# A change to a kernel

A Trainium2 kernel in Tile. Each change is traced through the code before it is run; then its result is given, and at the end why.

## The inputs

From the reference program:

~~~python
kernel_name = 'mk_adaln_d1_jaxref_r4_0a29e5'
_drawn_inputs = setup_inputs
def setup_inputs(seed: int=0):
    np.random.seed(seed)
    _w = jnp.asarray
    def _L0_attn_setup():
        import jax, jax.numpy as jnp
        import numpy as np
        B, C, L = (64, 128, 1024)
        key = jax.random.key(seed)
        x = jax.random.normal(key, (B, C, L), dtype=jnp.float32)
        return {'x': x}
    _L0_attn_in = _L0_attn_setup()
    def _L0_ffn_setup():
        import jax, jax.numpy as jnp
        import numpy as np
        D_MODEL = 1024
        D_FF = 2752
        key = jax.random.key(seed)
        k1, k2, k3, k4 = jax.random.split(key, 4)
        x = jax.random.normal(k1, (2, 512, D_MODEL), dtype=jnp.float32)
        W_gate = jax.random.normal(k2, (D_FF, D_MODEL), dtype=jnp.float32) * D_MODEL ** (-0.5)
        W_up = jax.random.normal(k3, (D_FF, D_MODEL), dtype=jnp.float32) * D_MODEL ** (-0.5)
        W_down = jax.random.normal(k4, (D_MODEL, D_FF), dtype=jnp.float32) * D_FF ** (-0.5)
        return {'x': x, 'W_gate': W_gate, 'W_up': W_up, 'W_down': W_down}
    _L0_ffn_in = _L0_ffn_setup()
    _L0_c = _w((lambda *s: np.random.randn(*s).astype(np.float32) * 0.05)(2, 1024))
    _L0_wmod = _w((lambda *s: np.random.randn(*s).astype(np.float32) * 0.05)(1024, 6 * 1024) * 1024 ** (-0.5))
    _d = {'L0_attn_x': _L0_attn_in['x'], 'L0_ffn_W_gate': _L0_ffn_in['W_gate'], 'L0_ffn_W_up': _L0_ffn_in['W_up'], 'L0_ffn_W_down': _L0_ffn_in['W_down'], 'L0_c': _L0_c, 'L0_wmod': _L0_wmod}
    _x0 = _d['L0_attn_x']
    _d['L0_attn_x'] = jax.random.normal(jax.random.fold_in(jax.random.key(seed), 1), (2, 2048, 1024), dtype=_x0.dtype)
    del _x0
    return _d
def setup_inputs(seed=0):
    import zlib
    import numpy as np
    out = dict(_drawn_inputs(seed))
    spreads = {}
    factors = {}
    for name, (base, spread) in spreads.items():
        noise = np.random.default_rng([zlib.crc32(name.encode()), seed]).standard_normal(out[name].shape)
        drawn = base * np.exp(spread * noise) if base else spread * noise
        out[name] = jnp.asarray(drawn.astype(out[name].dtype))
    for name, factor in factors.items():
        out[name] = (out[name] * factor).astype(out[name].dtype)
    return out
~~~

## The kernel

This version passes the check below. Parts that the changes do not touch are left out, as marked.

~~~python
from contextlib import ExitStack
import concourse.bass as bass
import concourse.tile as tile
from concourse import bass_isa, mybir
from concourse._compat import with_exitstack
F32 = mybir.dt.float32
F16 = mybir.dt.float16
I32 = mybir.dt.int32
AF = mybir.ActivationFunctionType
ALU = mybir.AluOpType
AX = mybir.AxisListType
PSUM = bass.MemoryType.PSUM
DRAM = bass.MemoryType.DRAM
P = 128
D = 1024
KB = D // P
# ... lines 17 to 19 left out
NF = FF // P
FT = FF - NF * P
NP = NF // 2
KD = 20
KH = KD // 2
TU = 256
NU = NTOK // TU
# ... lines 27 to 29 left out
GU_STEPS = (("X", 1), ("Y", 6), ("Z", 5), ("X", 2), ("Y", 7), ("Z", 3), ("Y", 4))
DN_STEPS = (("X", 1), ("Z", 5), ("Y", 6), ("X", 2), ("Y", 7), ("Z", 3), ("Y", 4))
# ... lines 32 to 34 left out
def adaln_kernel(ctx, tc, x, xT, wgp, wg20, wgl, wd, wd20, wd21, wmod, cT, out, nunits=NU):
    nc = tc.nc
    V, S, G, T, Q = nc.vector, nc.scalar, nc.gpsimd, nc.tensor, nc.sync
    const = ctx.enter_context(tc.tile_pool(name="const", bufs=1))
    small = ctx.enter_context(tc.tile_pool(name="small", bufs=2))
    tmp = ctx.enter_context(tc.tile_pool(name="tmp", bufs=2))
    evp = ctx.enter_context(tc.tile_pool(name="evp", bufs=2))
    wp = ctx.enter_context(tc.tile_pool(name="wp", bufs=5))
    dr = ctx.enter_context(tc.tile_pool(name="dr", bufs=1, space=DRAM))
    ps = ctx.enter_context(tc.tile_pool(name="ps", bufs=2, space=PSUM))
    def ct(shape, name, dt=F32):
        return const.tile(shape, dt, tag=name, name=name)
    big = ct([P, 3, KB * 2 * TU], "big")
    hbt = ct([P, 8 * 4 * TU], "hbt")
    H = ct([P, NF + 1, 2, TU], "H")
    rot = ct([P, 2 * KH * TU], "rot")
    mix = ct([P, 4 * D + 3 * 2 * TU], "mix")
    wt = mix[:, 0:2 * D].bitcast(F16).rearrange("p (a b c d) -> p a b c d", a=2, b=2, c=KB)
    hp = mix[:, 2 * D:3 * D].bitcast(F16).rearrange("p (a b c) -> p a b c", a=2, b=2)
# ... lines 54 to 57 left out
    zt = big[:, 2].rearrange("p (k n c) -> p k n c", k=KB, n=2)
    flat = lambda t: t.rearrange("p a b -> p (a b)")
    def et_tile(tag):
        i = ets[tag].pop(0)
        ets[tag].append(i)
        return mix[:, 3 * D + i * 2 * TU:3 * D + (i + 1) * 2 * TU].rearrange("p (n c) -> p n c", n=2)
    def xtile(u):
        return big[:, u % 2].rearrange("p (k n c) -> p k n c", k=KB, n=2)
    ident = ct([P, P], "ident")
    index = tmp.tile([P, P], F32, tag="acc", name="index", bufs=1)
    V.memset(index[:, 0:1], 0.0)
    one = ct([P, 1], "one")
    V.memset(one, 1.0)
    for n in (1, 2, 4, 8, 16, 32, 64):
        V.tensor_single_scalar(index[:, n:2 * n], index[:, 0:n], float(n), ALU.add)
    at_p = ps.tile([P, 1], F32, tag="st", name="at_p")
    T.matmul(at_p, index[0:1, :], one[0:1], start=True, stop=True)
    V.tensor_copy(one, at_p)
    V.tensor_scalar(ident, index, one, None, ALU.is_equal)
    ones = ct([P, P], "ones")
    V.memset(ones, 1.0 / D)
    pick = ct([P, 34], "pick")
    V.memset(pick, 0.0)
    V.memset(pick[:, 2:3], 1.0 / D)
    epst = ct([P, 1], "epst")
    V.memset(epst, EPS)
    mark = {}
    def laid_out(col):
        pa = ps.tile([P, P], F32, tag="st", name="pa")
        T.matmul(pa, col.broadcast_to([P, P]), ident, start=True, stop=True)
        return pa
    def largest(pa):
        a = small.tile([P, 1], F32, tag="p2a", name="p2a")
        V.tensor_reduce(a, pa, AX.X, ALU.max)
        return a
    def bound(col):
        b = small.tile([P, 1], F32, tag="p2b", name="p2b")
# ... lines 95 to 101 stand in the diff
        V.tensor_single_scalar(inv.bitcast(I32), c, 0x1A000000, ALU.add)
    def pow2_from_sumsq(col, s, inv):
        pow2_end(laid_out(bound(col)), s, inv)
    def sumsq(src, col):
        n = src.shape[-1] * (src.shape[-2] if src.ndim > 2 else 1)
        j = evp.tile([P, D], BF16, tag="junk", name="junk", bufs=1) if n <= D else mix[:, 4 * D:].bitcast(BF16)
        p = src.shape[0]
        jv = j[0:p, 0:n]
        if src.ndim > 2:
            jv = jv.rearrange("p (a b) -> p a b", a=src.shape[1])
        S.activation(jv, src, AF.Square, accum_out=col)
    def rsqrt(dst, v, shape, pool, tag):
        s = pool.tile(shape, F32, tag=tag, name=tag + "s")
        S.activation(s, v, AF.Sqrt, bias=epst)
        n = shape[-1]
        for o in range(0, n, P):
            V.reciprocal(dst[:, o:min(n, o + P)], s[:, o:min(n, o + P)])
        V.scalar_tensor_tensor(s, v, EPS, dst, ALU.add, ALU.mult)
        V.scalar_tensor_tensor(s, s, -0.5, dst, ALU.mult, ALU.mult)
        V.scalar_tensor_tensor(dst, s, 1.5, dst, ALU.add, ALU.mult)
    def high(dst_hi, src, s, on_pool):
        if on_pool:
            G.tensor_scalar(dst_hi, src, s, 0.0, ALU.mult, ALU.add)
        else:
            mark["hi"] = S.activation(dst_hi, src, AF.Copy, scale=s)
    def split(dst_hi, dst_lo, src, s, on_pool=False):
        high(dst_hi, src, s, on_pool)
        return V.scalar_tensor_tensor(dst_lo, src, s, dst_hi, ALU.mult, ALU.subtract)
    csT = ct([P, KB, 32], "csT")
    V.memset(csT, 0.0)
    craw = small.tile([P, KB, 2], F32, tag="craw", name="craw", bufs=1)
    Q.dma_start(craw, cT)
    S.activation(csT[:, :, 0:2], craw, AF.Silu)
    sel = ct([P, 2, 2], "sel")
    iv4 = ident.rearrange("p (a h c) -> p a h c", a=2, h=2)[:, :, :, 0:2]
# ... lines 137 to 142 left out
    slots = [H[:, 4 * i:4 * i + 4].rearrange("p (k a) n c -> p k (a n c)", k=2) for i in range(5)]
    slots_x = [hbt[:, i * 2 * D:(i + 1) * 2 * D].rearrange("p (k c) -> p k c", k=2) for i in range(4)]
    slots.insert(3, mix[:, 0:2 * D].rearrange("p (k c) -> p k c", k=2))
    last_load = [None]
    def mod_load(j, kk, slots):
        wm = slots[kk % len(slots)]
        last_load[0] = Q.dma_start(wm, wmod[2 * kk * P:(2 * kk + 2) * P, j * D:(j + 1) * D].rearrange("(k p) e -> p k e", p=P))
        return wm
    def mod_mul(pm, kk, wm):
        for i in range(2):
            for h in range(2):
                o = 32 * (2 * i + h)
                last = T.matmul(pm[o:o + 32], csT[:, 2 * kk + i], wm[:, i, h * 512:(h + 1) * 512],
                                start=kk == 0, stop=kk == KB // 2 - 1, skip_group_check=True)
        return last
    def mod_row(j, pm, E=S):
        row = evp.tile([P, 512], F32, tag="ev", name=f"row{j}", bufs=3)
        S.copy(row, pm) if E is S else E.tensor_copy(row, pm)
# ... lines 161 to 178 left out
    def mod_section(j, slots, tag):
        pm = ps.tile([P, 512], F32, tag=tag, name=f"pm{j}")
        for kk in range(KB // 2):
            mod_mul(pm, kk, mod_load(j, kk, slots))
            yield
        mod_end(j, pm, tag)
    def gate(g):
        sg = small.tile([P, KB, 2], F32, tag="sg", name="sg")
        V.tensor_scalar(sg, g, 0.0, -0.5, ALU.is_ge, ALU.add)
        ab = small.tile([P, KB, 2], F32, tag="ab", name="ab")
        V.tensor_scalar(ab.bitcast(I32), g.bitcast(I32), 0x7FFFFFFF, None, ALU.bitwise_and)
        V.scalar_tensor_tensor(g, ab, 0.5, sg, ALU.max, ALU.mult)
    hpf = mix[:, 2 * D:3 * D]
    xnat = [t.rearrange("p (c e) -> p c e", c=2) for r in (hbt, big[:, 1], rot)
            for t in (r[:, i * 2 * D:(i + 1) * 2 * D] for i in range(r.shape[-1] // (2 * D)))]
    stat = dr.tile([NU, 2, 2, TU], F32, tag="stat", name="stat")
# ... lines 195 to 212 left out
    def stats(s, n):
# ... lines 214 to 216 left out
        for c in range(NC):
            st = small.tile([P, 2, 6], F32, tag="bst", name="bst")
# ... lines 219 to 236 left out
    def z_of(E, s, n, c):
        src, dst = x_tiles(s)[n][:, c], z_tiles(s)[n][:, c]
        r, nb = toks[:, s, 0, n, c:c + 1], nbs[:, s % 2, n, c:c + 1]
        if E is S:
# ... lines 241 to 250 left out
    def x_turn(src, k):
        pz = ps.tile([P, 2, NC, P], F32, tag="Z", name="pz")
# ... lines 253 to 256 left out
    def x_turned(dst, k, pz, E):
        d = dst[:, k].rearrange("p n (c t) -> p n c t", c=NC)
        S.copy(d, pz) if E is S else V.tensor_copy(d, pz)
    def add(s, i, g, src):
        for h in range(2):
            mark["sums", s] = T.matmul(sums_ps[32 * (g + h):32 * (g + h) + 32], pick[:, 2 - i:34 - i],
                                       src[:, h * 512:(h + 1) * 512], start=s == 0 and i == 0 and src is first_z[g // 2],
                                       stop=s == NU - 1, skip_group_check=True)
    first_z = [z_first[n][:, 0] for n in range(2)]
    def square(s, n, c):
        zq = wp.tile([P, 2 * KH * P], F16, tag="w", name="zq").bitcast(F32)[:, 0:D]
# ... lines 268 to 289 left out
    def x_step(s, between):
# ... lines 291 to 297 left out
        z_of(G, s, 1, 0)
        for n in range(2):
            z_of(S, s, n, 1)
        for c in range(NC):
            G.tensor_tensor(zz_at[c], z[c][0], z[c][1], ALU.mult)
# ... lines 303 to 305 left out
        zq.append(square(s, 1, 0))
# ... lines 307 to 311 left out
        if s == NU - 2:
            pzs.extend(x_turn(z_first, k) for k in (TURNED, TURNED + 1))
# ... lines 314 to 323 left out
    s_gu = ct([P, NP + 2], "s_gu")
    s_wd = ct([P, 1], "s_wd")
    inv_gu = ct([P, NP + 2], "inv_gu")
    inv_f = ct([P, NP + 2], "inv_f")
    inv_wd = ct([P, 5], "inv_wd")
    AS_IS = range(0, NP, 2)
    PAIRS = {1: list(range(NP + 1)), 2: [p ^ 1 for p in range(NP)] + [NP]}
    BUILT = {1: [p for p in PAIRS[1] if p not in AS_IS], 2: list(AS_IS)}
    dgu = {(p, i): dr.tile([P, 2 * min(2, NF - 2 * p) * 4 * P], F16, tag=f"dgu{p}_{i}", name=f"dgu{p}_{i}")
           for p in range(NP + 1) for i in range(0 if p in AS_IS else 1, 8)}
# ... lines 334 to 338 left out
    def gu_src(p):
        return wgp[p] if p < NP else wg20
    ORDER = [i for _, i in GU_STEPS]
    BLOCKS = (1, 2, 0, 4)
    PLAIN = {1: 0, 2: 1, 4: 3}
    AHEAD0, AHEAD1 = 3, 4
    def scale_of(sq, s, inv):
        c = small.tile([P, 1], F32, tag="sqc", name="sqc")
        V.tensor_reduce(c, sq, AX.X, ALU.max)
        pow2_from_sumsq(c, s, inv)
    def combine(q, i):
        a11, a12, a21, a22 = q
        if i == 6:
            V.tensor_tensor(a21, a11, a21, ALU.subtract)
            V.tensor_tensor(a22, a22, a21, ALU.subtract)
        if i == 5:
            V.tensor_tensor(a11, a22, a11, ALU.add)
        if i == 3:
            V.tensor_tensor(a12, a12, a22, ALU.subtract)
        return {3: a12, 5: a11, 6: a22, 7: a21}[i]
    class Pair:
        def __init__(self, p, slots, base=None):
            self.p, self.n, self.base = p, min(2, NF - 2 * p) * 4 * P, base
            self.q = four(base, self.n) if slots is None else [t[:, 0:self.n] for t in slots]
            self.s = s_gu[:, p:p + 1]
            self.sq = small.tile([P, 4 if base is None else 2], F32, tag="sqp", name="sqp", bufs=3)
            self.w = {}
        def load(self, blocks=(0, 2, 3, 1)):
            for i in blocks:
                mark["load"] = Q.dma_start(self.q[i], gu_src(self.p)[:, i])
        def sums(self, i):
            sumsq(self.q[i], self.sq[:, i:i + 1])
        def sums_of_two(self, i):
            sumsq(self.base[:, 2 * i * self.n:2 * (i + 1) * self.n], self.sq[:, i:i + 1])
        def scale_start(self):
            c = small.tile([P, 1], F32, tag="sqc", name="sqc")
            V.tensor_reduce(c, self.sq, AX.X, ALU.max)
            return bound(c)
        def scale_end(self, pa):
# ... lines 378 to 388 stand in the diff
            high(w[:, 0:self.n], self.q[i], self.s, on_pool)
        def low(self, i):
            w = self.w[i]
            V.scalar_tensor_tensor(w[:, self.n:], self.q[i], self.s, w[:, 0:self.n], ALU.mult, ALU.subtract)
        def store(self, i, w):
            if i != 2 or self.p in AS_IS:
                Q.dma_start(dgu[self.p, BLOCKS[i]], w)
        def operand(self, i):
            w = self.w[i] = wtile(2 * self.n, "wo")
            split(w[:, 0:self.n], w[:, self.n:], combine(self.q, i), self.s)
            Q.dma_start(dgu[self.p, i], w)
    class Stream:
        def __init__(self, u):
            self.items = [(p, i) for p in PAIRS[u] for i in (range(4) if self.as_is(u, p) else ORDER)]
            self.u, self.to_build, self.w, self.n, self.src = u, list(BUILT[u]), {}, 0, {}
            self.at = 0
        @staticmethod
        def as_is(u, p):
            return u == 1 and p in AS_IS
        def next_source(self):
            if self.to_build:
                p = self.to_build.pop(0)
                self.src[p] = Pair(p, ring(self.n))
                self.n += 1
                self.src[p].load()
        def make(self, k):
            while self.at <= min(k, len(self.items) - 1):
                p, i = self.items[self.at]
                self.at += 1
                if p in BUILT[self.u] and i not in PLAIN:
                    self.src[p].operand(i)
                    self.w[p, i] = self.src[p].w.pop(i)
                    if i == 3:
                        self.next_source()
                else:
                    w = self.w[p, i] = wtile(2 * min(2, NF - 2 * p) * 4 * P, "wo")
                    Q.dma_start(w, dgu[p, BLOCKS[i] if self.as_is(self.u, p) else i])
    NXT = 3
    FROM, EVERY = 8, {1: 2, 2: 2}
    spare = hbt[:, KB * 2 * TU:]
    def four(base, n=D):
# ... lines 430 to 436 stand in the diff
        return [at(4 * p + j) for j in (0, 3, 1, 2)]
    class Down:
        def __init__(self):
            n = self.n = KH * P
            self.q = [rot[:, i * n:(i + 1) * n] for i in range(4)]
            self.place = [spare[:, i * n:(i + 1) * n].bitcast(F16).rearrange("p (g h c) -> p g h c", g=2, h=2)
                          for i in range(3)]
            self.at = 0
        def load(self, m, blocks):
            for i in blocks:
                Q.dma_start(self.q[i], wd[m][:, i])
        def sums(self, i):
            if i == 0:
                self.sq = small.tile([P, 2], F32, tag="sqd", name="sqd")
            sumsq(rot[:, 2 * i * self.n:2 * (i + 1) * self.n], self.sq[:, i:i + 1])
        def scale_start(self):
# ... lines 453 to 460 stand in the diff
                self.at += 1
                src = self.q[{3: 1, 5: 0, 6: 3, 7: 2, **PLAIN}[i]]
                split(w[:, :, 0], w[:, :, 1], src.rearrange("p (g c) -> p g c", g=2), s_wd)
                Q.dma_start(dwd[m, i], w.rearrange("p g h c -> p (g h c)"))
    def prep_wd_last():
        r, r1 = [spare[:, i * D:(i + 1) * D] for i in range(2)]
        V.memset(r1, 0.0)
        Q.dma_start(r, wd20)
        Q.dma_start(r1[0:FT], wd21)
        yield
        sq = small.tile([P, 2], F32, tag="sqt", name="sqt")
        for i, rr in enumerate((r, r1)):
            sumsq(rr, sq[:, i:i + 1])
        s = small.tile([P, 1], F32, tag="s_wl", name="s_wl", bufs=1)
        scale_of(sq, s, inv_wd[:, 4:5])
        V.tensor_scalar(gbt, mods[5], inv_wd[:, 4:5], None, ALU.mult)
        yield
        for i, rr in enumerate((r, r1)):
            ww = wt[:, i].rearrange("p h m c -> p h (m c)")
            split(ww[:, 0], ww[:, 1], rr, s)
        S.copy(wt[FT:P, 1, 0], wt[0:FT, 1, 0])
        yield
    class LeftOver:
        r = hpf
        def load(self):
            Q.dma_start(self.r, wgl)
        def sums(self):
            self.sq = small.tile([P, 1], F32, tag="sq1", name="sq1")
# ... lines 489 to 497 stand in the diff
            Q.dma_start(dgl, w)
    def mod_b_shift():
        mx = small.tile([P, 1], F32, tag="mx1", name="mx1", bufs=1)
        V.tensor_reduce(mx, mods[3].rearrange("p k n -> p (k n)"), AX.X, ALU.max, apply_absolute_value=True)
        V.tensor_single_scalar(mx, mx, 1e-15, ALU.max)
        return mx
    def mod_b_start(mx1):
        mx = small.tile([P, 1], F32, tag="mx", name="mx")
        V.tensor_reduce(mx, mods[4].rearrange("p k n -> p (k n)"), AX.X, ALU.max, apply_absolute_value=True)
        V.scalar_tensor_tensor(mx, mx, 33.0, mx1, ALU.mult, ALU.add)
        return laid_out(mx)
    def mod_b_end(pa):
        ma = largest(pa)
        pe = small.tile([P, 1], F32, tag="mpe", name="mpe")
        V.tensor_scalar(pe.bitcast(I32), ma.bitcast(I32), 0x7F800000, None, ALU.bitwise_and)
        r = small.tile([P, 1], F32, tag="p2r", name="p2r")
        V.reciprocal(r, pe)
        for n, src in (("b1", mods[4]), ("sb", mods[3])):
            mods[n] = ct([P, KB, 2], n + "s")
            V.tensor_scalar(mods[n], src, r, KSC, ALU.mult, ALU.mult)
        inv_h = mods["inv_h"] = ct([P, 1], "inv_h")
        V.tensor_single_scalar(inv_h, pe, 1.0 / KSC, ALU.mult)
    alpha = ct([P, 2, 2, KB], "alpha")
    beta = ct([P, 2, KB], "beta")
    def prep(u):
        xt, z = xtile(u), zt
        def load(q):
            Q.dma_start(xt[:, q:q + 2].rearrange("p k n c -> p (k n c)"), xT[u][:, q * 2 * TU:(q + 2) * 2 * TU])
        load(0)
        Q.dma_start(bct, stat[u].partition_broadcast(P))
        E = V
        nb = [bct[:, i].rearrange("p n c -> p (n c)") for i in range(2)]
        f3 = lambda t: t.rearrange("p k n c -> p k (n c)")
        zf, xf = f3(z), f3(xt)
        for q in range(0, KB, 2):
            if q + 2 < KB:
                load(q + 2)
# ... lines 535 to 538 left out
        new_acc = lambda: tmp.tile([P, 2 * TU], F32, tag="acc", name="acc", bufs=1)
        def total(acc, name):
            t = tmp.tile([P, 2 * TU], F32, tag="o", name=name, bufs=3)
            G.partition_all_reduce(t, acc, P, bass_isa.ReduceOp.add)
            S.activation(t, t, AF.Copy, scale=1.0 / D)
            return t
        acc = new_acc()
        for q in range(KB):
            o = tmp.tile([P, 2, TU], F32, tag="o", name="o", bufs=3)
# ... lines 548 to 558 left out
        for q in range(KB):
# ... lines 560 to 562 left out
            else:
                sq = tmp.tile([P, 2 * TU], F32, tag="o", name="sq", bufs=3)
# ... lines 565 to 582 left out
    class Second:
# ... lines 584 to 587 left out
        def stat(self):
            Q.dma_start(bct, stat[1].partition_broadcast(P))
        def load(self, q):
            Q.dma_start(self.x[:, q:q + 2].rearrange("p k n c -> p (k n c)"), xT[1][:, q * 2 * TU:(q + 2) * 2 * TU])
        def z(self, ks):
            nb = [bct[:, i].rearrange("p n c -> p (n c)") for i in range(2)]
            for k in ks:
                V.tensor_tensor(self.zf[:, k], self.xf[:, k], nb[1], ALU.add)
                V.tensor_tensor(self.zf[:, k], self.zf[:, k], nb[0], ALU.mult)
        def y_start(self, qs):
            for q in qs:
                o = self.o[q] = tmp.tile([P, 2, TU], F32, tag="o", name="o", bufs=3)
                for n in range(2):
                    S.activation(o[:, n], zt[:, q, 0], AF.Identity, scale=alpha[:, n, 0, q:q + 1], bias=beta[:, n, q:q + 1])
        def y_end(self, qs):
            for q in qs:
                o = self.o.pop(q)
# ... lines 605 to 607 left out
                if q == 0:
                    self.acc = tmp.tile([P, 2 * TU], F32, tag="acc", name="acc", bufs=1)
                else:
                    V.tensor_tensor(self.acc, self.xf[:, 0] if q == 1 else self.acc, self.xf[:, q], ALU.add)
        def total(self, name):
            t = self.t = tmp.tile([P, 2 * TU], F32, tag="r2", name=name)
            G.partition_all_reduce(t, self.acc, P, bass_isa.ReduceOp.add)
        def mean(self):
            S.activation(self.t, self.t, AF.Copy, scale=1.0 / D)
        def dev(self, qs):
            for q in qs:
                V.tensor_tensor(self.zf[:, q], self.xf[:, q], self.t, ALU.subtract)
            for q in qs:
                if q == 0:
                    sq = self.acc = tmp.tile([P, 2 * TU], F32, tag="acc", name="acc", bufs=1)
                else:
                    sq = self.o[q] = tmp.tile([P, 2 * TU], F32, tag="o", name="sq", bufs=3)
                S.activation(sq, self.zf[:, q], AF.Square)
        def add(self, qs):
            for q in qs:
                V.tensor_tensor(self.acc, self.acc, self.o.pop(q), ALU.add)
        def root(self):
            self.s = tmp.tile([P, 2 * TU], F32, tag="o", name="rs", bufs=3)
# ... lines 631 to 649 left out
    def first_y(between):
# ... lines 651 to 653 left out
        out_tile = lambda: tmp.tile([P, 2, TU], F32, tag="o", name="o", bufs=3)
        ahead = {2: out_tile()}
        for q in ahead:
            for n in range(2):
                G.tensor_scalar(ahead[q][:, n], zt[:, q, 0], alpha[:, n, 0, q:q + 1], beta[:, n, q:q + 1], ALU.mult, ALU.add)
        for q in range(KB):
            on_pool = q not in (1, 4, 7)
            if q in ahead:
                po = o = ahead[q]
            else:
                po = ps.tile([P, 2, TU], F32, tag="XY"[q % 2], name="po")
                o = out_tile() if on_pool else po
# ... lines 666 to 669 left out
            (G if on_pool else V).tensor_tensor(x0[:, q], o, x0[:, q], ALU.add)
# ... lines 671 to 674 left out
        mean = evp.tile([P, 512], F32, tag="ev", name="mean", bufs=3)[:, 0:P]
# ... lines 676 to 684 left out
    def first_dev(pm, between):
        nb = 2 * TU // P
        pv = ps.tile([P, P], F32, tag="st", name="pvar")
        for q in range(KB):
            V.tensor_tensor(zf0[:, q], xf0[:, q], pm, ALU.subtract)
            sq = (evp.tile([P, 2, TU], F32, tag="ev", name="sqe", bufs=3).rearrange("p n c -> p (n c)") if q % 2 else
                  tmp.tile([P, 2 * TU], F32, tag="o", name="sq", bufs=3))
            if q in (1, 3, 5):
                G.tensor_tensor(sq, zf0[:, q], zf0[:, q], ALU.mult)
# ... lines 694 to 739 left out
    def gu_plain(p, tick, asq):
        nf = min(2, NF - 2 * p)
        inv = inv_f[:, p:p + 1]
        pt = {(m, f): ps.tile([P, 2, TU], F32, tag="XYZ"[(4 * p + 2 * m + f) % 3], name=f"g{m}{f}")
              for m in range(2) for f in range(nf)}
        for at, i in enumerate((0, 2, 1, 3) if p == 0 else range(4)):
            m, kh = i // 2, i % 2
            w = pairs[p].w.pop(i).rearrange("p (h f k c) -> p h f k c", h=2, f=nf, k=4)
# ... lines 748 to 754 left out
            if kh and m == 0:
                for f in range(nf):
                    pt["s", f] = evp.tile([P, 2, TU], F32, tag="ev", name="silp", bufs=3)
                late.append(lambda: [S.activation(pt["s", f], pt[0, f], AF.Silu, scale=inv) for f in range(nf)])
            if kh and m == 1:
                late.append(lambda: [V.scalar_tensor_tensor(H[:, 2 * p + f], pt[1, f], inv, pt["s", f], ALU.mult, ALU.mult)
                                     for f in range(nf)])
                late.append(lambda: sumsq(H[:, 2 * p:2 * p + nf].rearrange("p f n c -> p (f n c)"), asq[:, p:p + 1]))
            tick(at)
    def gu_as_is(p, ws, asq, tick):
        inv = inv_f[:, p:p + 1]
        pt = {(m, f): ps.tile([P, 2, TU], F32, tag="XYZ"[(4 * p + 2 * m + f) % 3], name=f"g{m}{f}")
              for m in range(2) for f in range(2)}
        for i in range(4):
# ... lines 769 to 777 left out
            if kh:
                for f in range(2):
                    if m == 0:
                        sil = evp.tile([P, 2, TU], F32, tag="ev", name="silp", bufs=3)
                        S.activation(sil, pt[m, f], AF.Silu, scale=inv)
                        pt["s", f] = sil
                    else:
                        mark["pair", p] = V.scalar_tensor_tensor(H[:, 2 * p + f], pt[m, f], inv, pt["s", f], ALU.mult, ALU.mult)
# ... lines 786 to 791 left out
    def gu_pair(u, p, ws, asq, tick):
# ... lines 793 to 795 left out
        inv = inv_f[:, p:p + 1]
        et = lambda tag: (evp.tile([P, 2, TU], F32, tag=tag, name=tag, bufs=3) if tag == "ev" else et_tile(tag))[:, 0:nf]
        seen = set()
        for si, (a, i) in enumerate(GU_STEPS):
# ... lines 800 to 812 left out
            if si == 2:
                e5 = et("e5")
                S.copy(e5, pt["Z"])
            if si == 3:
                sl = et("sil")
                S.activation(sl, pt["X"], AF.Silu, scale=inv)
# ... lines 819 to 822 left out
            if si == 5:
                V.tensor_tensor(u2, pt["Z"], u2, ALU.add)
                sr = et("sil")
                S.activation(sr, u2, AF.Silu, scale=inv)
                V.scalar_tensor_tensor(H[:, 2 * p:2 * p + nf, 1], c22, inv, sr, ALU.mult, ALU.mult)
            if si == 6:
                c21 = et("ev")
                V.tensor_tensor(c21, pt["Y"], e1, ALU.add)
                mark["pair", p] = V.scalar_tensor_tensor(H[:, 2 * p:2 * p + nf, 0], c21, inv, sl, ALU.mult, ALU.mult)
            tick(si)
        sumsq(H[:, 2 * p:2 * p + nf].rearrange("p f n c -> p (f n c)"), asq[:, p:p + 1])
    def gu_left_over(u, w, asq, between=lambda: None):
# ... lines 835 to 844 left out
        inv = inv_f[:, NP + 1:NP + 2]
        sl = et_tile("sil")
        up = evp.tile([P, 2, TU], F32, tag="ev", name="up", bufs=3)
        S.activation(sl[0:FT], pl[0:FT], AF.Silu, scale=inv[0:FT])
        S.activation(up[0:FT], pl[FT:P], AF.Copy, scale=inv[FT:P])
        V.memset(asq[:, NP + 1:NP + 2], 0.0)
        V.tensor_tensor(H[0:FT, NF], up[0:FT], sl[0:FT], ALU.mult)
        sumsq(H[0:FT, NF].rearrange("p n c -> p (n c)"), asq[0:FT, NP + 1:NP + 2])
    def unit(u, side, nxt):
        xt = xtile(u)
        asq = small.tile([P, NP + 2], F32, tag="asq", name="asq")
        sc = [small.tile([P, 1], F32, tag=f"sA{i}", name=f"sA{i}") for i in range(2)]
        iv = [small.tile([P, 1], F32, tag=f"iA{i}", name=f"iA{i}") for i in range(2)]
        def close_scale(i, lo, hi):
            c = small.tile([P, 1], F32, tag="cm", name="cm")
# ... lines 860 to 864 left out
        def right_dn(si):
            i = DN_STEPS[si][1]
            dst = rot16[:, si % 2]
            for lo, hi in CH:
# ... lines 869 to 878 left out
                mark["lo", si] = split(dst[:, 0, lo:hi], dst[:, 1, lo:hi], src, sc[0])
                mark["hi", si] = mark["hi"]
        wd_last = prep_wd_last()
        taken, before = 0, None
        for p in PAIRS.get(u, range(NP + 1)):
# ... lines 884 to 890 left out
            elif u in streams:
                st = streams[u]
                def tick(si):
# ... lines 894 to 896 left out
                    if taken > FROM and taken % EVERY[u] == 0:
                        with tc.issue_after(mark["pair", before].ins), tc.issue_after(mark["load"].ins):
                            run_gen(side)
                ws = lambda i: st.w.pop((p, i))
# ... lines 901 to 915 left out
            if p == NP - 1 and u not in (0, 2) or u == 2 and p == NP - 2:
                close_scale(0, 0, NP)
        if u == 0:
            gu_left_over(u, left.w, asq, between=beside_left_over)
            in_text.close()
            in_order.close()
            side = second.rest()
        else:
            w = wtile(2 * D, "wl")
# ... lines 925 to 927 left out
        close_scale(1, NP, NP + 2)
        if u == 0:
            for m in range(KB):
                V.tensor_scalar(gbw[:, m], mods[5][:, m], inv_wd[:, m % 4:m % 4 + 1], None, ALU.mult)
            next(wd_last)
        cA = small.tile([P, KB, 2], F32, tag="cA", name="cA")
        cB = small.tile([P, KB, 2], F32, tag="cB", name="cB")
# ... lines 935 to 942 left out
        for si, (a, i) in enumerate(DN_STEPS):
            if si + 1 < 7:
                right_dn(si + 1)
            else:
                for f in range(2):
                    n = FT if f else P
                    split(hp[0:n, f, 0], hp[0:n, f, 1], H[0:n, KD + f].rearrange("p n c -> p (n c)"), sc[1][0:n])
                S.copy(hp[FT:P, 1, 0], hp[0:FT, 1, 1])
            for mm in range(4):
                h, j = mm // 2, mm % 2
                w = wtile(2 * KH * P, f"wd{i}_{mm}")
# ... lines 954 to 960 left out
            for h in range(2):
                for to in TO[si]:
                    for j in range(2):
                        add_to(a, h, j, 2 * h + j + 4 * (to[0] == "2"), int(to[1] == "2"))
            if u == 0 and si < 2:
                next(wd_last)
                if si == 0:
                    V.tensor_scalar(cB, gbt, iv[1], None, ALU.mult)
            if nxt is not None:
                if si < 4:
                    for _ in range(4):
                        run_gen(side)
                if si == 3:
                    for _ in side:
                        pass
                if si >= 4:
                    with tc.issue_after(mark["lo", NXT].ins), tc.issue_after(mark["hi", NXT].ins):
                        run_gen(nxt)
                        run_gen(nxt)
        if u + 1 in BUILT and nxt is not None:
            st = streams[u + 1] = Stream(u + 1)
            st.next_source()
            st.make(AHEAD1)
        for m in range(KB):
            pB = ps.tile([P, 2 * TU], F32, tag="XZ"[m % 2], name="pB")
            for i, (k, wa, ha, n) in enumerate(LAST):
                T.matmul(pB, wt[0:n, k, wa, m, :], hp[0:n, k, ha, :], start=i == 0, stop=i == len(LAST) - 1)
            for n in range(2):
                V.scalar_tensor_tensor(xt[:, m, n], pB[:, n * TU:(n + 1) * TU], cB[:, m, n:n + 1], xt[:, m, n],
                                       ALU.mult, ALU.add)
            if nxt is None and m > 3:
                Q.dma_start(out[u][:, m:m + 1], xt[:, m:m + 1].rearrange("p m n c -> p m (n c)"))
            elif m % 2:
                Q.dma_start(out[u][:, m - 1:m + 1], xt[:, m - 1:m + 1].rearrange("p m n c -> p m (n c)"))
    def first_tick(i):
# ... lines 996 to 1064 stand in the diff
            if t - t0 == 3:
                down.sums(0)
# ... lines 1067 to 1075 stand in the diff
                combine(down.q, 6)
            if t - t0 == 8:
                combine(down.q, 5)
                down.operands(m, (6, 5))
# ... lines 1080 to 1098 stand in the diff
            second.root()
            second.r = tmp.tile([P, 2 * TU], F32, tag="r2", name="r2")
# ... lines 1101 to 1137 stand in the diff
    streams = {}
    bounds = {}
    pairs = {0: Pair(0, four(H[:, 12:20].rearrange("p a n c -> p (a n c)")))}
    in_order = ExitStack()
    in_order.enter_context(tc.manual_schedule(engines={mybir.EngineType.SP}))
    in_text = ExitStack()
    in_text.enter_context(tc.manual_schedule(engines={getattr(mybir.EngineType, e) for e in ENGINES}))
    for g in range(4):
        x_load(g)
    w0, w1 = [mod_load(0, kk, slots[0:4]) for kk in range(2)], []
    stats(0, 0)
    stats(0, 1)
    for k in range(KB):
        x_turned(xtile(0), k, x_turn(x_tiles(0), k), S)
    root(0)
    pms, rows, pts = {}, {}, {}
    def steps_of(j, ws, kks):
        if 0 in kks:
            pms[j] = ps.tile([P, 512], F32, tag="st" if j in (0, 1, 5) else "Z", name=f"pm{j}")
        for kk in kks:
            mod_mul(pms[j], kk, ws[kk])
    def row_of(j, E=S):
        rows[j] = mod_row(j, pms[j], E)
    def turn_of(j):
        pts[j] = mod_turn(j, rows[j], "st" if j in (0, 1, 5) else "Z")
    for g in range(NU - 1):
        def between():
            if g == 2:
                steps_of(0, w0, (2, 3))
            if g == 5:
                steps_of(1, w1, (0, 1))
        x_step(g, between)
        if g + 4 < NU:
            x_load(g + 4)
        if g == 0:
            w0 += [mod_load(0, kk, slots[0:4]) for kk in (2, 3)]
        if g == 1:
            steps_of(0, w0, (0, 1))
        if g in (2, 3):
            w1 += [mod_load(1, kk, slots[0:4]) for kk in (2 * g - 4, 2 * g - 3)]
# ... lines 1178 to 1181 left out
    w2 = [mod_load(2, kk, slots_x) for kk in range(4)]
    last_step(NU - 1, lambda: steps_of(1, w1, (2, 3)))
    w3 = [mod_load(3, kk, slots[0:4]) for kk in range(4)]
# ... lines 1185 to 1188 left out
    steps_of(2, w2, (0, 1))
# ... lines 1190 to 1209 left out
    row = evp.tile([P, 512], F32, tag="ev", name="srow", bufs=3)
    S.copy(row, sums_ps)
    dummy = small.tile([P, 1], F32, tag="dum", name="dum", bufs=1)
# ... lines 1213 to 1215 left out
    steps_of(2, w2, (2, 3))
    w4 = [mod_load(4, kk, slots_x) for kk in range(4)]
    hk = lambda t: t.rearrange("p (h b) -> p b h", h=2)
    for i, (t, f) in enumerate(((Sz[:, :, 0], a1[:, :, 0]), (Sz[:, :, 1], a1[:, :, 1]), (Zz[:, 0, 0], aa[:, 0, 0]),
                                (Zz[:, 1, 1], aa[:, 1, 1]), (Zz[:, 0, 1], aa[:, 0, 1]), (Zz[:, 1, 0], aa[:, 1, 0]))):
        j = min(i, 4)
        V.scalar_tensor_tensor(hk(t), pq[:, :, 2 * j:2 * j + 2], float(D), hk(f), ALU.mult, ALU.mult)
# ... lines 1223 to 1237 left out
    pairs[0].load()
# ... lines 1239 to 1249 left out
    pairs[1] = Pair(1, four(rot))
    pairs[1].load()
    last_of_text = Q.dma_start(stat.rearrange("s w n (c p) -> (s w n c) p", p=P), rows_at)
    pairs[2] = Pair(2, None, PLACE[2])
    pairs[2].load()
    def in_y(q):
        if q in (1, 2, 4, 5):
            steps_of(3, w3, [(1, 2, 4, 5).index(q)])
# ... lines 1258 to 1260 left out
    steps_of(4, w4, (0, 1))
    def in_dev(q):
# ... lines 1263 to 1265 left out
        if q in (3, 5):
            steps_of(4, w4, [2 + q // 4])
    pv = first_dev(pm, in_dev)
    rs = evp.tile([P, 512], F32, tag="ev", name="rs", bufs=3)[:, 0:P]
# ... lines 1270 to 1289 left out
    bounds[0] = pairs[0].scale_start()
    pp = laid_out(bounds[0])
    warm(2)
    first_h2(pr, (2,))
    pairs[0].scale_end(pp)
    pairs[0].high(0, True)
    first_h2(pr, (3,))
    pairs[0].inv()
# ... lines 1298 to 1310 left out
    bounds[1] = pairs[1].scale_start()
# ... lines 1312 to 1316 left out
def layouts(L0_attn_x, L0_ffn_W_gate, L0_ffn_W_up, L0_ffn_W_down, L0_c, L0_wmod):
    import numpy as np
    A = np.ascontiguousarray
# ... lines 1320 to 1323 left out
    down = np.asarray(L0_ffn_W_down)
    wm = np.stack([w[:n].reshape(NF, P, 2, 4, P).transpose(0, 4, 2, 3, 1) for w in (gate, up)], axis=2)
    wgp = A(wm[:2 * NP].reshape(NP, 2, P, 4, 4 * P).transpose(0, 2, 3, 1, 4).reshape(NP, P, 4, 8 * P))
    wg20 = A(wm[2 * NP].reshape(P, 4, 4 * P))
    wgl = A(np.concatenate([w[n:].reshape(FT, KB, P).transpose(2, 1, 0) for w in (gate, up)], axis=2).reshape(P, D))
    dT = down.T
    d6 = dT[:KD * P].reshape(2, KH, P, 2, 4, P).transpose(4, 2, 3, 0, 1, 5)
    return dict(
# ... lines 1332 to 1336 left out
        wd=A(d6.reshape(4, P, 4, KH * P)),
        wd20=A(dT[KD * P:n].reshape(P, D)),
        wd21=A(dT[n:].reshape(FT, D)),
# ... lines 1340 to 1342 left out
def kernel(**inputs):
# ... lines 1344 to 1357 left out
    return np.ascontiguousarray(o.reshape(2, NTOK, D))
~~~

## The check

Each version is built for the chip and then run in the instruction-level simulator with its race detector on. The run must end, and the outputs must be finite and agree with the reference within bounds. A version can fail by a data race, a semaphore race, a deadlock, NaN or inf, wrong values, a read of memory that it has not written, or a refusal by the build. The simulator fills memory that was never written with NaN and refuses most reads of bytes that still belong to an earlier tile. Tile gives a tile its slot at its first write; tiles of one tag take their slots in the order in which the code first writes them, while other ready work may be reordered; a deadlock over slots is found when the kernel is built.

## Change 1, to the kernel above

~~~diff
--- before.py
+++ after.py
@@ -95,7 +95,12 @@
         V.tensor_scalar(b, col, 1e-30, 1e38, ALU.max, ALU.min)
         return b
     def pow2_end(pa, s, inv):
-        a = largest(pa)
+        pow2_of(largest(pa), s, inv)
+    def top(col):
+        a = small.tile([P, 1], F32, tag="p2g", name="p2g", bufs=3)
+        G.partition_all_reduce(a, col, P, bass_isa.ReduceOp.max)
+        return a
+    def pow2_of(a, s, inv):
         c = small.tile([P, 1], I32, tag="p2c", name="p2c")
         V.tensor_scalar(c, a.bitcast(I32), 1, 0x7F800000, ALU.logical_shift_right, ALU.bitwise_and)
         V.tensor_scalar(s.bitcast(I32), c, -1.0, float(0x65000000), ALU.mult, ALU.add)
@@ -378,11 +383,13 @@
             pow2_end(pa, self.s, inv_gu[:, self.p:self.p + 1])
         def scale(self):
             self.scale_end(laid_out(self.scale_start()))
+        def scale_of_top(self, a):
+            pow2_of(a, self.s, inv_gu[:, self.p:self.p + 1])
         def inv(self):
             V.tensor_scalar(inv_f[:, self.p:self.p + 1], inv_gu[:, self.p:self.p + 1], mods["inv_h"], None, ALU.mult)
         def block(self, i):
             w = self.w[i] = wtile(2 * self.n, "wq")
-            split(w[:, 0:self.n], w[:, self.n:], self.q[i], self.s, on_pool=i % 2 == 1)
+            split(w[:, 0:self.n], w[:, self.n:], self.q[i], self.s, on_pool=i == 3 or i == 1 and self.p == 1)
             self.store(i, w)
         def high(self, i, on_pool):
             w = self.w[i] = wtile(2 * self.n, "wq")
@@ -430,7 +437,7 @@
         return [base[:, i * n:(i + 1) * n] for i in range(4)]
     Hf = H.rearrange("p a n c -> p (a n c)")
     HT = 2 * TU
-    PLACE = {2: big[:, 1], 3: big[:, 2], 4: Hf[:, 12 * HT:20 * HT], 5: mix[:, 0:4 * D], 6: Hf[:, 12 * HT:20 * HT],
+    PLACE = {2: spare, 3: mix[:, 0:4 * D], 4: Hf[:, 12 * HT:20 * HT], 5: mix[:, 0:4 * D], 6: Hf[:, 12 * HT:20 * HT],
              7: mix[:, 0:4 * D], 8: Hf[:, 14 * HT:22 * HT], 9: mix[:, 0:4 * D], 10: Hf[:, 18 * HT:22 * HT]}
     def ring(p):
         at = lambda j: rot[:, j % 6 * D:(j % 6 + 1) * D] if j % 6 < 5 else hpf
@@ -453,8 +460,8 @@
             c = small.tile([P, 1], F32, tag="sqc", name="sqc")
             V.tensor_reduce(c, self.sq, AX.X, ALU.max)
             return bound(c)
-        def scale_end(self, m, pa):
-            pow2_end(pa, s_wd, inv_wd[:, m:m + 1])
+        def scale_of_top(self, m, a):
+            pow2_of(a, s_wd, inv_wd[:, m:m + 1])
         def operands(self, m, ids):
             for i in ids:
                 w = self.place[self.at % 3]
@@ -489,9 +496,9 @@
             sumsq(self.r, self.sq)
         def scale_start(self):
             return bound(self.sq)
-        def operand(self, pa):
+        def operand(self, a):
             s = small.tile([P, 1], F32, tag="swl", name="swl")
-            pow2_end(pa, s, inv_gu[:, NP + 1:NP + 2])
+            pow2_of(a, s, inv_gu[:, NP + 1:NP + 2])
             V.tensor_scalar(inv_f[:, NP + 1:NP + 2], inv_gu[:, NP + 1:NP + 2], mods["inv_h"], None, ALU.mult)
             w = self.w = wtile(2 * D, "wl0")
             split(w[:, 0:D], w[:, D:], self.r, s)
@@ -996,69 +1003,74 @@
         if i == 0:
             for b in (0, 2, 1, 3):
                 pairs[0].store(b, first_w[b])
+            second.stat()
+            for k in range(0, KB, 2):
+                second.load(k)
+        if i == 1:
+            w5.extend(mod_load(5, kk, slots[4:6]) for kk in range(2))
         if i == 2:
             pairs[1].scale_end(laid_out(bounds[1]))
             pairs[1].inv()
             for b in range(2):
                 pairs[1].block(b)
             late.pop(0)()
-            w5.extend(mod_load(5, kk, slots_x[2:4]) for kk in range(2))
+            pairs[3] = Pair(3, None, PLACE[3])
+            pairs[3].load(range(4))
         if i == 3:
             for b in range(2, 4):
                 pairs[1].block(b)
-            pairs[3] = Pair(3, None, PLACE[3])
-            pairs[3].load(range(4))
             for b in range(2):
                 pairs[2].sums_of_two(b)
     T_WD = {9 * m + 4: m for m in range(4)}
-    LOADS = {(1, 4 * (q - 3) + b + 1): (q, b) for q in (4, 5, 6, 7, 9) for b in range(4)}
-    LOADS.update({(1, 21): (8, 3), (1, 22): (8, 0), (1, 23): (8, 1), (1, 24): (8, 2), (1, 31): (10, 0), (2, 31): (10, 1),
-                  (1, 32): (10, 2), (2, 32): (10, 3)})
-    Y0 = {17: (0,), 18: (1,), 23: (2, 3), 24: (4, 5), 25: (6,), 26: (7,)}
-    Y1 = {18: (0,), 23: (1,), 24: (2, 3), 25: (4, 5), 26: (6,), 27: (7,)}
-    DEV = {32: (0, 1), 33: (2, 3), 34: (4,), 35: (5,), 36: (6, 7)}
-    ADD = {33: (1,), 34: (2, 3), 35: (4,), 36: (5,), 37: (6, 7)}
+    LOADS = {}
+    SUMS = {4 * q - 7 + b + (q == 4): (q, b) for q in range(3, NP + 1) for b in range(2)}
+    for q in (5, 6, 7, 9):
+        LOADS.update({4 * (q - 3) + b + 1: (q, (b,)) for b in range(4)})
+    LOADS.update({8: (4, (0, 1)), 21: (8, (3,)), 22: (8, (0,)), 23: (8, (1,)), 24: (8, (2,)),
+                  31: (10, (0, 1)), 32: (10, (2, 3))})
+    Z = {4: (0, 1), 5: (2, 3), 6: (4, 5), 7: (6, 7)}
+    Y0 = {7: (0,), 8: (1,), 9: (2,), 14: (3,), 15: (4,), 16: (5,), 17: (6,), 18: (7,)}
+    Y1 = {8: (0,), 9: (1,), 14: (2,), 15: (3,), 16: (4,), 17: (5,), 18: (6,), 23: (7,)}
+    DEV = {26: (0, 1), 27: (2,), 32: (3, 4), 33: (5,), 34: (6,), 35: (7,)}
+    ADD = {27: (1,), 32: (2,), 33: (3, 4), 34: (5,), 35: (6,), 36: (7,)}
     def later_tick(p, i, asq, s_h, inv_h, right):
         t = 4 * p + i
         if i == 0:
             close, sums_of_h = late[:2]
             del late[:2]
             asqs.append(sums_of_h)
-        for l in (1, 2):
-            if (l, t) in LOADS:
-                q, b = LOADS[l, t]
-                if q not in pairs:
-                    pairs[q] = Pair(q, None, PLACE[q])
-                pairs[q].load((b,))
+        if t in LOADS:
+            q, bs = LOADS[t]
+            if q not in pairs:
+                pairs[q] = Pair(q, None, PLACE[q])
+            pairs[q].load(bs)
+            if t == 9:
+                pairs[4].load((2, 3))
         m = T_WD.get(t)
         if m is not None:
-            down.load(m, (0,))
+            down.load(m, (0,) if m else range(4))
         m = T_WD.get(t - 1)
-        if m is not None:
+        if m:
             down.load(m, (1, 2, 3))
-        if t in (5, 6):
-            w5.append(mod_load(5, t - 3, slots_x[2:4]))
-        if 8 <= t < 12:
-            if t == 8:
-                second.stat()
-            second.load(2 * (t - 8))
         if t == 35:
             left.load()
-        if i == 3 and p + 2 <= NP:
-            bounds[p + 2] = pairs[p + 2].scale_start()
         if i == 0 and t > 4 and p + 1 <= NP:
-            pairs[p + 1].scale_end(pas.pop(p + 1))
+            pairs[p + 1].scale_of_top(tops.pop(p + 1))
             pairs[p + 1].inv()
         if t == 4:
-            bounds[2] = pairs[2].scale_start()
+            tops[2] = top(pairs[2].scale_start())
         if t == 5:
-            pairs[2].scale_end(pas.pop(2))
+            pairs[2].scale_of_top(tops.pop(2))
             pairs[2].inv()
             pairs[2].block(0)
         if t > 4 and p + 1 <= NP:
             pairs[p + 1].block(i)
         if i == 0:
             close()
+        if t in (5, 6):
+            w5.append(mod_load(5, t - 3, slots[4:6]))
+        if i == 3 and p + 2 <= NP:
+            tops[p + 2] = top(pairs[p + 2].scale_start())
         if asqs and (i == 3 or t == 40):
             asqs.pop()()
         for t0, m in T_WD.items():
@@ -1067,9 +1079,9 @@
             if t - t0 == 4:
                 down.sums(1)
             if t - t0 == 5:
-                bounds["wd"] = down.scale_start()
+                tops["wd"] = top(down.scale_start())
             if t - t0 == 6:
-                down.scale_end(m, pas.pop("wd"))
+                down.scale_of_top(m, tops.pop("wd"))
                 down.operands(m, (4, 1))
             if t - t0 == 7:
                 down.operands(m, (2,))
@@ -1080,19 +1092,19 @@
             if t - t0 == 9:
                 combine(down.q, 3)
                 down.operands(m, (7, 3))
-        if p + 2 <= NP and i in (1, 2):
-            pairs[p + 2].sums_of_two(i - 1)
-        if 14 <= t < 18:
-            second.z((2 * t - 28, 2 * t - 27))
+        if t in SUMS:
+            q, b = SUMS[t]
+            pairs[q].sums_of_two(b)
+        second.z(Z.get(t, ()))
         second.y_end(Y1.get(t, ()))
         second.y_start(Y0.get(t, ()))
-        if t == 27:
+        if t == 23:
             second.total("mean")
-        if t == 29:
+        if t == 25:
             second.mean()
         second.add(ADD.get(t, ()))
         second.dev(DEV.get(t, ()))
-        if t == 37:
+        if t == 36:
             second.total("var")
         if t == 39:
             second.mean()
@@ -1101,37 +1113,35 @@
         if t == 38:
             left.sums()
         if t == 39:
-            bounds["left"] = left.scale_start()
+            tops["left"] = top(left.scale_start())
         if t == 40:
-            left.operand(pas.pop("left"))
-        if t == 8:
+            left.operand(tops.pop("left"))
+        if t == 9:
             row_of(5)
-        if t == 10:
+        if t == 11:
             mod_put(5, pts[5])
             gate(mods[5])
         if t == 41:
             c = small.tile([P, 1], F32, tag="cm", name="cm")
             V.tensor_reduce(c, asq[:, 0:NP], AX.X, ALU.max)
-            bounds["h"] = bound(c)
+            tops["h"] = top(bound(c))
+        if t == 42:
+            pow2_of(tops.pop("h"), s_h, inv_h)
         if t == 43:
-            pow2_end(pas.pop("h"), s_h, inv_h)
             right()
         if i == 1:
             late.pop(0)()
-        if t == 9:
+        if t in (4, 5, 7, 8):
+            steps_of(5, w5, ((4, 5, 7, 8).index(t),))
+        if t == 10:
             turn_of(5)
-        for q in (2, p + 2, "wd", "left") + (("h",) if t == 42 else ()):
-            if q in bounds:
-                pas[q] = laid_out(bounds.pop(q))
-        if t in (4, 5, 6, 7):
-            steps_of(5, w5, (t - 4,))
     def beside_left_over():
         for j in range(7):
             second.rsqrt(j)
             if j == 3:
                 for f in late:
                     f()
-    pas = {}
+    tops = {}
     w5 = []
     asqs = []
     down, left, second = Down(), LeftOver(), Second()
~~~

### Trace

Step 1. The diff, in order.
- Hunk 1 splits `pow2_end` into `pow2_of(largest(pa))` and adds `top(col)`, a GpSimd `partition_all_reduce` max into a [P,1] tile, tag "p2g", 3 bufs.
- Hunk 2 adds `scale_of_top`. `block` now puts the high half on GpSimd for i == 3, or for i == 1 of pair 1.
- Hunk 3 changes PLACE: 2 moves from `big[:, 1]` to `spare`, and 3 moves from `big[:, 2]` to `mix[:, 0:4 * D]`.
- Hunks 4 and 5 make Down and LeftOver take the reduced column instead of a PSUM tile.
- Hunk 6 moves `second.stat/load` to first tick 0, w5 to `slots[4:6]` and the pair 3 load to first tick 2. It rewrites LOADS, SUMS, Z, Y0, Y1, DEV and ADD.
- Hunks 7 to 9 move the row 5 steps and replace `pas` by `tops`, so those "st" PSUM tiles go.
- Nothing after `w5 = []`, `down, left, second = ...` changes, so the main text stays as printed.

Step 2. `top` and `pow2_of`. Source and destination are SBUF [P,1] float32 tiles, so GpSimd has no PSUM operand. An all-reduce gives every partition the maximum, as `largest(laid_out(col))` did. `pow2_of` reads `a.bitcast(I32)` in SBUF. Tag "p2g" adds a few bytes per partition. At i == 3, `tops[p+2]` is written, and at the next i == 0 it is popped as `tops.pop(p+1)` for the new p: t = 7 makes tops[3], t = 8 pops it. `tops[2]` is made at t = 4 and popped at t = 5. "wd" goes from t0+5 to t0+6, "left" from 39 to 40, and "h" from 41 to 42. Every key is present before its pop.

Step 3. The w5 slots. `slots` has five H views, with mix inserted at index 3, so slots[4] is H[12:16] and slots[5] is H[16:20]. Loads kk 0 and 1 come at first tick 1, over the source blocks of pair 0. Blocks of pair 0 are stored from `first_w` at tick 0, so their operands exist by then. kk 2 is loaded at t = 5 after step kk 0 at t = 4. kk 3 is loaded at t = 6 after step kk 1 at t = 5. Steps kk 2 and 3 run at t = 7 and 8. PLACE[4] is Hf[12*512 : 20*512], with blocks 0 and 1 in slots[4] and 2 and 3 in slots[5]. At t = 8, `pairs[4].load((0, 1))` comes after step kk 2. At t = 9, `pairs[4].load((2, 3))` comes after step kk 3. The row is copied at 9, turned at 10 and put at 11. The order is right.

Step 4. Pair 3 in mix. It loads at first tick 2, has its sums at SUMS t = 5 and 6 (4*3-7 = 5), and its blocks at t = 8 to 11. Pair 5 shares the place: block 0 is loaded at t = 9 after `pairs[3].block(0)` at t = 8, and block 3 at t = 12 after t = 11. Each overwrite follows its last read in the text. Pair 4's sums fall at 10 and 11 by the `(q == 4)` term, after its loads at 8 and 9.

Step 5. Second. `big[:, 1]` is now free of pair 2 and `big[:, 2]` of pair 3, so second x can load at tick 0 and z can start at t = 4. Y0 takes q = 0 at 7 and Y1 ends it at 8; q = 7 starts at 18 and ends at 23, with `total("mean")` in that same tick after `y_end`. DEV squares precede the matching ADD in each case: 26 then 27, 27 then 32, 32 then 33, and 35 then 36. At most two "o" squares are open at t = 32, since `add` pops before `dev` makes the next. With 3 bufs that fits.

Step 6. Pair 2 in `spare`. `spare = hbt[:, KB * 2 * TU:]`, and 8*2*256 = 4096; hbt has 8*4*256 = 8192 columns, so spare is columns 4096 to 8191. Pair 2 has n = 1024 and `four(base, n)` covers all 4096. Who else uses these columns when `pairs[2].load()` is traced? `slots_x[i]` is `hbt[:, i*2048:(i+1)*2048]`, so slots_x[2] is 4096 to 6143 and slots_x[3] is 6144 to 8191. Together they are exactly spare.

Step 7. The text order of those users, unchanged by the diff:
- `w4 = [mod_load(4, kk, slots_x) for kk in range(4)]` puts wmod rows 512 to 1023 of section 4 (kk 2 and 3) into spare.
- `pairs[2] = Pair(2, None, PLACE[2])` and `pairs[2].load()` follow. They now DMA `wgp[2]` over all of spare.
- `steps_of(4, w4, (0, 1))` reads slots_x[0] and [1], which are intact.
- In `first_dev`, `in_dev` calls `steps_of(4, w4, [2 + q // 4])` for q = 3 (kk = 2) and q = 5 (kk = 3). `mod_mul` reads slots_x[2] and [3] there.

Does anything reload w4 or delay the pair 2 load? Every printed w4 load precedes it. The left-out lines are unchanged, and with PLACE[2] in `big[:, 1]` this order did no harm. Tile derives dependencies from traced order, so the matmuls wait for the pair 2 DMAs and read gate and up weights. All accesses are ordered and the bytes are written, so this is neither a race nor NaN.

Step 8. Size of the error. csT is silu(0.05·z), about 0.025. The wrong weights have spread 1/32 against wmod's 0.05/32. Over 512 rows the stray term is about sqrt(512)*0.025*0.031 = 0.018, where the right term is about 0.0009. It goes into `mods[4]`, which `mod_b_end` turns into the scale "b1". Each channel of the FFN input is then off by about two percent. `gate` holds the FFN gate at magnitude 0.25 or more, so the error reaches the output. The kernel splits operands into fp16 high and low parts, which suggests bounds far below that; the bound itself is not printed.

Step 9. The other places on the spare side. Down's `place` views in spare are first written at t = 10, after pair 2's last block at t = 7. `prep_wd_last` comes later still. Those hold.

Step 10. Weighing. The reduction route, w5, pair 3 and Second all trace in order. The one fault is certain on every schedule: pair 2's load overwrites w4[2] and w4[3] before their matmuls. The forecast is finite but wrong outputs; the remaining doubt is the unseen tolerance and builder limits.

Verdict before the run: it gives wrong values (chance of passing: 6 in 100).

### Result

The version read memory that it had not written, or went out of bounds.

~~~text
RuntimeError: Attempt to read data for sbuf tensor sqp_1678 (id: 193) accessed memory that's potentially conflicting with
  - sqp_975 (line 369, id: 116)
~~~

## Trying a fix

`sqp_1678` was read over bytes still owned by `sqp_975`; line 369 belongs to the latter. `SUMS` puts pair 4's sums at t = 10 and 11. At 11, `tops[p + 2] = top(pairs[p + 2].scale_start())` reduces both columns before the later `if t in SUMS` writes column 1. With three "sqp" slots, pair 1's four columns likely preceded pair 4 there. The `(q == 4)` term sets this off. Pair 4's loads at 8 and 9 allow 9 and 10; other pairs finish one tick before their scale. Separately, `PLACE` 2 as `spare` lets `pairs[2].load()` overwrite w4[2] and w4[3], as step 7 found. That load must follow `first_dev`, whose `in_dev` reads them; its first printed use is first tick 3, so `spare` can stay.

~~~diff
--- before.py
+++ after.py
@@ -1024,5 +1024,5 @@
     T_WD = {9 * m + 4: m for m in range(4)}
     LOADS = {}
-    SUMS = {4 * q - 7 + b + (q == 4): (q, b) for q in range(3, NP + 1) for b in range(2)}
+    SUMS = {4 * q - 7 + b: (q, b) for q in range(3, NP + 1) for b in range(2)}
     for q in (5, 6, 7, 9):
         LOADS.update({4 * (q - 3) + b + 1: (q, (b,)) for b in range(4)})
@@ -1262,5 +1262,4 @@
     last_of_text = Q.dma_start(stat.rearrange("s w n (c p) -> (s w n c) p", p=P), rows_at)
     pairs[2] = Pair(2, None, PLACE[2])
-    pairs[2].load()
     def in_y(q):
         if q in (1, 2, 4, 5):
@@ -1277,4 +1276,5 @@
             steps_of(4, w4, [2 + q // 4])
     pv = first_dev(pm, in_dev)
+    pairs[2].load()
     rs = evp.tile([P, 512], F32, tag="ev", name="rs", bufs=3)[:, 0:P]
     rv = ps.tile([P, P], F32, tag="X", name="rv")
~~~

Pair 4 now has both sums by t = 10, before its scale at 11, and both follow its loads. Pair 2's DMAs are traced after the last section 4 matmul, so `spare` changes content only once w4 is consumed. No tile or byte is added. The remaining risk lies in left-out lines: an earlier use of pair 2, another user of `spare`, or an ordering on the SP queue that the moved load disturbs. Chance of passing: 77 in 100.

The patched version passed the check.

The run confirms that the patched version passes; it was not run on a chip. Sums at 9 and 10 cure the early read without added order. The moved load restores the order in which w4[2] and w4[3] are read before `spare` is overwritten, but no run tested it alone, and it gives up pair 2's earlier load. "Must follow `first_dev`" is too strict: `in_dev` last reads w4 at q = 5. The slot's history is inferred.

## Why change 1 failed

A reduce over a whole tile needs every column written earlier in traced order. Before the change, `sums_of_two(i - 1)` ran at i = 1 and 2, ahead of `scale_start` at i = 3. A chip would take whatever column 1 of the slot held, likely an old sum, into the maximum and omit blocks 2 and 3. The scale is a power of two with a matching inverse, so values may stay good, depending on the data (not run).

The trace in hindsight. Step 4 compared pair 4's sums at 10 and 11 only with the loads. Step 2 covered `tops[p+2]` at i == 3 but checked only that each key exists before its pop. Putting t = 11 through `later_tick` in text order shows the reduce ahead of the second sum. Step 10's claims that the reduction route traces in order, and that the pair 2 load is the one fault, were therefore false.

The overlap and order in steps 6 and 7 hold, and the patched version mends them. The failing run stopped at the read and never compared outputs, so it neither confirms nor refutes the wrong values that step 10 forecast. Step 8 estimated an error of two percent in the FFN input but never weighed the gated branch against the residual it is added to, and the bound is not printed. An overwrite shown by the printed order is not yet a certain failure of the check.

To carry over. When a schedule table replaces fixed ticks, compute producer and consumer ticks for every key, above all one with a special offset. Where the two are equal, compare their order inside the tick body.
